# A change to a kernel

A Trainium2 kernel in Tile for eight cores. Each change is traced through the code before it is run; then its result is given, and at the end why.

## The inputs

From the reference program:

~~~python
kernel_name = 'mk_conv_preact_d2_conv_nchw256_4bc721'
~~~

The reference program's inputs, by name, type and shape, before any split over the cores:

~~~text
x: bfloat16 [8, 256, 64, 64]
L0_conv_w_qkv: bfloat16 [768, 256, 1, 1]
L0_conv_w_dw: bfloat16 [768, 1, 5, 5]
L0_conv_w_pw: bfloat16 [768, 8, 1, 1]
L0_conv_w_proj: bfloat16 [256, 512, 1, 1]
L1_conv_weight: bfloat16 [256, 256, 3, 3]
L1_conv_bias: bfloat16 [256]
~~~

## The kernel

This version passes the check below.

~~~python
import numpy as np
import ml_dtypes
import concourse.bass as bass
from concourse import mybir
from concourse.libnrt import PhysicalAddress
from concourse.replica_groups import get_dma_mask_from_physical, logical_to_physical_core_id
BF = mybir.dt.bfloat16
F16 = mybir.dt.float16
F32 = mybir.dt.float32
ALU = mybir.AluOpType
ACTF = mybir.ActivationFunctionType
E = mybir.EngineType
GN_EPS = 1e-5
ATT_EPS = 1e-15
POOLY = (2, 5)
def input_shard_spec():
    return {"x": (("core_a", "core_b", "hbm"), None, None, None)}
def _constants():
    p = np.arange(128)
    parts = []
    offs = {}
    def put(name, a):
        full = np.zeros((128, a.shape[1]), np.float32)
        full[: a.shape[0]] = a
        offs[name] = (sum(q.shape[1] for q in parts), a.shape[1])
        parts.append(full)
    put("ident", np.eye(128))
    gA = (p // 64) * 8 + p % 8
    put("mask1", (gA[:, None] == gA[None, :]).astype(np.float32))
    put("mask2", ((p[:, None] // 32 == p[None, :] // 32) & (p[:, None] % 4 == p[None, :] % 4)).astype(np.float32))
    put("sel2", (p[:, None] // 4 == np.arange(32)[None, :]).astype(np.float32))
    c64 = np.arange(64)
    put("selA", (c64[None, :] % 16 == gA[:, None]).astype(np.float32))
    put("selB", (c64[None, :] % 16 == p[:, None] // 8).astype(np.float32))
    for kind, g in enumerate((gA, p // 8)):
        for par in range(2):
            put(f"bc{kind}{par}", (p[:, None] % 32 == 16 * par + g[None, :]).astype(np.float32))
    q = np.arange(64)
    e = [((q[:, None] == q[None, :] // 8) & (q[None, :] % 8 == d)).astype(np.float32) for d in range(8)]
    s = [(q[:, None] == 8 * o + q[None, :] // 8).astype(np.float32) for o in range(8)]
    c2 = np.concatenate(e + s, 1).astype(ml_dtypes.bfloat16)
    cb = np.concatenate(parts, 1).astype(ml_dtypes.bfloat16)
    g8 = (p[:, None] // 8 == p[None, :] // 8).astype(np.float32) / 8
    s2 = (p[:, None] // 4 == np.arange(32)[None, :]).astype(np.float32)
    cf = np.concatenate([g8, s2], 1).astype(np.float32)
    return cb, offs, cf, c2
def kernel(tc, ins, outs):
    nc = tc.nc
    x, out = ins["x"], outs[0]
    wq_d, wd_d, wp_d = ins["L0_conv_w_qkv"], ins["L0_conv_w_dw"], ins["L0_conv_w_pw"]
    wj_d, w3_d, b3_d = ins["L0_conv_w_proj"], ins["L1_conv_weight"], ins["L1_conv_bias"]
    cb, offs, cf, c2 = _constants()
    cb_d = nc.inline_tensor(cb, name="cbf16")
    cf_d = nc.inline_tensor(cf, name="cf32")
    c2_d = nc.inline_tensor(c2, name="c2bf16")
    I32 = mybir.dt.int32
    alt = [0]
    def evac(o, i, relu=False, eng=None):
        if eng is None:
            alt[0] += 1
            eng = "v" if alt[0] % 2 else "s"
        if eng == "v":
            if relu:
                nc.vector.tensor_scalar(o, i, 0.0, None, ALU.max)
            else:
                nc.vector.tensor_copy(o, i)
        else:
            nc.scalar.activation(o, i, ACTF.Relu if relu else ACTF.Copy)
    keep = tc.sbuf_pool(name="keep", bufs=1)
    with keep as kp:
        CB = kp.tile([128, cb.shape[1]], BF, name="CB")
        CF = kp.tile([128, cf.shape[1]], F32, name="CF")
        xt = kp.tile([128, 2, 64, 64], BF, name="xt")
        W3 = kp.tile([128, 2, 9, 256], F16, name="W3")
        bias = kp.tile([128, 2], F32, name="bias")
        b16 = kp.tile([128, 2], BF, name="b16")
        WX = kp.tile([128, 4, 256], BF, name="WX")
        WPA = kp.tile([128, 2, 256], BF, name="WPA")
        WPB = kp.tile([128, 8, 256], BF, name="WPB")
        DEN = kp.tile([128, 4, 2, 32], BF, name="DEN")
        epsA = kp.tile([128, 1], F32, name="epsA")
        st1 = kp.tile([128, 2, 5, 6], F32, name="st1")
        sa1 = kp.tile([128, 2, 2], F32, name="sa1")
        mv1 = kp.tile([128, 2, 2], F32, name="mv1")
        st2 = kp.tile([128, 2, 2, 8], F32, name="st2")
        def C(name):
            o, w = offs[name]
            return CB[:, o:o + w]
        def xload(eng, kt, hf):
            eng.dma_start(out=xt[:, kt, hf * 16:(hf + 1) * 16, :], in_=x[0, kt * 128:(kt + 1) * 128, hf * 16:(hf + 1) * 16, :])
        xload(nc.scalar, 0, 3)
        xload(nc.sync, 0, 0)
        xload(nc.scalar, 0, 2)
        for kt, hf in ((0, 1), (1, 0), (1, 3), (1, 2), (1, 1)):
            xload(nc.sync, kt, hf)
        nc.vector.memset(epsA[:], ATT_EPS)
        nc.gpsimd.memset(DEN[:], 0.0)
        G1 = CF[:, 0:128]
        G4K = kp.tile([128, 128], F32, name="G4K")[:]
        def group_norm_affine(ps, w, sums, tag, n):
            nc.tensor.matmul(ps, lhsT=w, rhs=sums, start=True, stop=True)
            sm = kp.tile([128, 12], F32, name=f"sm{tag}")
            t, v, y, nm = (sm[:, 2 * i:2 * i + n] for i in (2, 3, 4, 5))
            g = sm[:, 0:2 * n]
            nc.vector.tensor_copy(g, ps)
            nc.vector.tensor_tensor(t, g[:, 0:n], g[:, 0:n], ALU.mult)
            nc.vector.scalar_tensor_tensor(v, g[:, n:2 * n], GN_EPS, t, ALU.add, ALU.subtract)
            nc.vector.tensor_scalar(v, v, GN_EPS, None, ALU.max)
            nc.vector.tensor_scalar(y.bitcast(I32), v.bitcast(I32), 1, None, ALU.logical_shift_right)
            nc.vector.tensor_scalar(y.bitcast(I32), y.bitcast(I32), -1, 0x5F375A86, ALU.mult, ALU.add)
            for _ in range(2):
                nc.vector.tensor_tensor(t, y, y, ALU.mult)
                nc.vector.scalar_tensor_tensor(t, t, -0.5, v, ALU.mult, ALU.mult)
                nc.vector.scalar_tensor_tensor(y, t, 1.5, y, ALU.add, ALU.mult)
            return g[:, 0:n], y, nm
        cwp = tc.sbuf_pool(name="cw", bufs=1, side="right")
        cw = cwp.__enter__()
        with tc.sbuf_pool(name="ph1", bufs=1) as p1, tc.sbuf_pool(name="big", bufs=10) as bg, \
                tc.psum_pool(name="ps", bufs=1) as pp:
            def pa(name):
                return pp.tile([128, 2, 512], F32, name=name, tag="pa", bufs=2)
            def pb(name, dt=F32):
                return pp.tile([128, 512 if dt == F32 else 1024], dt, name=name, tag="pb", bufs=4)
            def big(name, shape, dt=BF):
                return bg.tile(shape, dt, name=name, tag="big")
            WqT = cw.tile([128, 2, 6, 128], BF, name="WqT")
            WT = cw.tile([128, 48, 5, 8, 4], BF, name="WT")
            D = [cw.tile([128, 8, 8, 68], BF, name=f"D{i}") for i in range(4)]
            w3n = p1.tile([128, 256, 9], BF, name="w3n")
            dwT = cw.tile([128, 48, 5, 4], BF, name="dwT")
            pwT = cw.tile([128, 48, 8], BF, name="pwT")
            S = {}
            blocks = [(0, 0), (0, 1), (1, 0), (2, 0), (1, 1), (2, 1)]
            for b in blocks:
                S[b] = big(f"S{b[0]}{b[1]}", [128, 8, 8, 68])
            X = big("X", [128, 4386])
            Y = big("Y", [128, 4386])
            wqn = X[:, 0:1536].rearrange("p (t i) -> p t i", t=6)
            dw8 = X[0:8, 1536:3936].rearrange("p (s g e) -> p s g e", s=3, g=32)
            wjb = Y[:, 0:2048].rearrange("p (t f r) -> p t f r", t=2, r=4)
            CB2 = Y[0:64, 2048:3072].rearrange("p (t f) -> p t f", f=64)
            pwn = Y[0:32, 3072:3264]
            pT = Y[0:64, 3264:3360].rearrange("p (s g) -> p s g", s=3)
            wjn = Y[:, 3360:4384].rearrange("p (t f) -> p t f", t=2)
            Q = {}
            def midx(s, h):
                return s * 2 + h
            nc.gpsimd.dma_start(out=CB[:, 0:128], in_=cb_d[:, 0:128])
            nc.gpsimd.dma_start(out=CF[:], in_=cf_d[:, :])
            nc.sync.dma_start(out=wqn, in_=wq_d[:, :, 0, 0].rearrange("(t p) i -> p t i", p=128))
            nc.sync.dma_start(out=pwn, in_=wp_d[:, :, 0, 0].rearrange("(g f) c -> g (f c)", f=24))
            nc.sync.dma_start(out=CB2, in_=c2_d[:, :].rearrange("p (t f) -> p t f", f=64))
            dw5 = wd_d[:, 0, :, :].rearrange("(g s c) a b -> s c g (a b)", s=3, c=8)
            for s in range(3):
                nc.sync.dma_start(out=dw8[:, s], in_=dw5[s])
            nc.sync.dma_start(out=CB[:, 128:], in_=cb_d[:, 128:])
            nc.sync.dma_start(out=wjn, in_=wj_d[:, :, 0, 0].rearrange("(t p) f -> p t f", p=128))
            nc.sync.dma_start(out=b16[:], in_=b3_d[:].rearrange("(t p) -> p t", p=128))
            w3v = w3_d[:].rearrange("(t p) i a b -> t p (i a b)", p=128)
            nc.sync.dma_start(out=w3n[:].rearrange("p i a -> p (i a)"), in_=w3v[0])
            for b in blocks:
                v = S[b][:].rearrange("p r k x -> p (r k) x")
                nc.gpsimd.memset(v[:, :, 0:2], 0.0)
                nc.gpsimd.memset(v[:, :, 66:68], 0.0)
            for i, t in enumerate(D):
                nc.gpsimd.memset(t[:, :, 7 * (i % 2), :], 0.0)
            sink = p1.tile([128, 1536], BF, name="sink")[:]
            nc.gpsimd.tensor_scalar(G4K, G1, 1.0 / 4096, None, ALU.mult)
            order = tc.manual_schedule(engines={E.Activation, E.DVE, E.PE, E.SP})
            order.__enter__()
            nc.scalar.activation(sink[:, 0:1], epsA[:], ACTF.Ln)
            for kt in range(2):
                xin = xt[:, kt, 40:64, :].rearrange("p a b -> p (a b)")
                nc.scalar.activation(sink[:], xin, ACTF.Copy, scale=1.0 / 4096, accum_out=sa1[:, 0, kt:kt + 1])
                nc.scalar.activation(sink[:], xin, ACTF.Square, scale=1.0 / 64, accum_out=sa1[:, 1, kt:kt + 1])
            for (kt, c) in ((0, 0), (0, 1), (0, 2), (0, 3), (0, 4), (1, 0), (1, 1), (1, 4), (1, 2), (1, 3)):
                nc.vector.bn_stats(st1[:, kt, c, :], xt[:, kt, c * 8:(c + 1) * 8, :].rearrange("p a b -> p (a b)"))
                if (kt, c) == (1, 2):
                    nc.vector.bn_aggr(mv1[:, :, 0], st1[:, 0].rearrange("p a b -> p (a b)"))
            nc.vector.bn_aggr(mv1[:, :, 1], st1[:, 1].rearrange("p a b -> p (a b)"))
            msq = kp.tile([128, 2], F32, name="msq")
            nc.vector.tensor_tensor(msq[:], mv1[:, 0, :], mv1[:, 0, :], ALU.mult)
            nc.vector.tensor_tensor(mv1[:, 1, :], mv1[:, 1, :], msq[:], ALU.add)
            sums1 = kp.tile([128, 4], F32, name="sums1")
            nc.vector.scalar_tensor_tensor(sums1[:], mv1[:].rearrange("p a k -> p (a k)"), 5.0 / 8, sa1[:].rearrange("p a k -> p (a k)"), ALU.mult, ALU.add)
            ps1 = pb("gnps")
            mu, rs, nm = group_norm_affine(ps1[:, 0:4], G1, sums1[:], "1", 2)
            xn = [big(f"xn{kt}", [128, 8, 8, 64]) for kt in range(2)]
            for rp in range(4):
                for kt in range(2):
                    xv = xt[:, kt].rearrange("p (k r) x -> p k (r x)", r=8)[:, :, rp * 128:(rp + 1) * 128]
                    nc.vector.tensor_scalar(xn[kt][:].rearrange("p k r x -> p k (r x)")[:, :, rp * 128:(rp + 1) * 128], xv, mu[:, kt:kt + 1], rs[:, kt:kt + 1], ALU.subtract, ALU.mult)
            for kt in range(2):
                t = pb("tq", BF)
                for ti in range(6):
                    nc.tensor.transpose(t[:, ti * 128:(ti + 1) * 128], wqn[:, ti, kt * 128:(kt + 1) * 128], C("ident"))
                v = t[:, 0:768].rearrange("p (g q s c) -> p s g c q", g=4, q=8, s=3)
                w = WqT[:, kt].rearrange("p m (g c q) -> p (m g) c q", g=2, c=8)
                for s in range(3):
                    evac(w[:, s * 4:s * 4 + 4], v[:, s], eng="s")
            t = pb("tpt", BF)
            for s in range(3):
                nc.tensor.transpose(t[0:64, s * 32:s * 32 + 32], pwn[:, s * 64:s * 64 + 64], C("ident")[0:32, 0:32])
            evac(pT.rearrange("p s g -> p (s g)"), t[0:64, 0:96], eng="s")
            t = pb("tpw")
            for o in range(8):
                for gp in range(2):
                    nc.tensor.matmul(t[gp * 64:gp * 64 + 64, o * 48:o * 48 + 48].rearrange("p (m q) -> p m q", q=8), lhsT=CB2[:, 8 + o, :], rhs=pT.rearrange("p s (h g q) -> p g (s h) q", h=2, g=2)[:, gp], start=True, stop=True)
            evac(pwT[:].rearrange("p i o -> p o i"), t[:, 0:384].rearrange("p (o i) -> p o i", o=8), eng="s")
            dwv = dw8.rearrange("p s (h g q) (a b) -> p g (s h) q a b", h=2, g=2, a=5)
            for ry in range(4):
                t = pb("tdw")
                for gp in range(2):
                    for dy in range(5):
                        nc.tensor.matmul(t[gp * 64:gp * 64 + 64, 0:240].rearrange("p (m q x) -> p m q x", m=6, q=8), lhsT=CB2[0:8, ry + dy, :], rhs=dwv[:, gp, :, :, dy, :], start=(dy == 0), stop=(dy == 4))
                evac(dwT[:, :, :, ry], t[:, 0:240].rearrange("p (i x) -> p i x", i=48), eng="s")
            for m0_ in (0, 16, 32):
                for dx in range(5):
                    (nc.vector if m0_ == 0 else nc.gpsimd).tensor_tensor(WT[:, m0_:m0_ + 16, dx, :, :], dwT[:, m0_:m0_ + 16, dx, None, :].to_broadcast([128, 16, 8, 4]), pwT[:, m0_:m0_ + 16, :, None].to_broadcast([128, 16, 8, 4]), ALU.mult)
            def qkv(s, h):
                m = midx(s, h)
                for rp in range(4):
                    t = pa("qk")
                    for r2 in range(2):
                        for kt in range(2):
                            nc.tensor.matmul(t[:, r2, :].rearrange("p (k x) -> p k x", k=8), lhsT=WqT[:, kt, m, :], rhs=xn[kt][:, :, 2 * rp + r2, :], start=(kt == 0), stop=(kt == 1))
                    evac(S[s, h][:, 2 * rp:2 * rp + 2, :, 2:66].rearrange("p r k x -> p (r k) x"), t[:].rearrange("p r (k x) -> p (r k) x", k=8))
            qkv(0, 0)
            dq = [0]
            def relayout(s, h, pool=POOLY):
                ds = []
                sv = S[s, h][:].rearrange("p r k x -> p r (k x)")
                for cp in range(2):
                    d = D[dq[0] % 4]
                    dq[0] += 1
                    dv = d[:].rearrange("(i y) g k x -> y i g (k x)", y=8)
                    for yy in range(8):
                        eng = nc.gpsimd if yy in pool else nc.sync
                        if cp == 0:
                            src = sv[:, (yy - 2) % 8]
                            if yy >= 2:
                                eng.dma_start(out=dv[yy], in_=src)
                            else:
                                eng.dma_start(out=dv[yy][:, :, 68:544], in_=src[:, 0:476])
                        else:
                            src = sv[:, (yy + 2) % 8]
                            if yy < 6:
                                eng.dma_start(out=dv[yy], in_=src)
                            else:
                                eng.dma_start(out=dv[yy][:, :, 0:476], in_=src[:, 68:544])
                    ds.append(d)
                return ds
            DD = {}
            DD[0, 0] = relayout(0, 0, ())
            qkv(0, 1)
            DD[0, 1] = relayout(0, 1, ())
            qkv(1, 0)
            qkv(2, 0)
            order.__exit__(None, None, None)
            order = tc.manual_schedule(engines={E.PE, E.SP})
            order.__enter__()
            for ot in range(2):
                nc.gpsimd.tensor_copy(wjb[:, ot], wjn[:, ot, 256:512][:, :, None].to_broadcast([128, 256, 4]))
            for h in range(2):
                t = pb("tj", BF)
                for ot in range(2):
                    src = wjn[:, ot, h * 128:(h + 1) * 128].rearrange("p (g q e) -> p g e q", g=2, q=8)
                    wja = cw.tile([128, 2, 8, 8], BF, name="wja", bufs=2)
                    nc.gpsimd.tensor_copy(wja[:], src)
                    nc.tensor.transpose(t[:, ot * 128:(ot + 1) * 128], wja[:].rearrange("p g a b -> p (g a b)"), C("ident"))
                evac(WPA[:, h, :], t[:, 0:256], eng="s")
            for blk in range(8):
                h, gqh, gp = blk // 4, (blk // 2) % 2, blk % 2
                t = pb("tj2", BF)
                for ot in range(2):
                    c0 = (16 * h + gp * 8 + gqh * 4) * 8
                    nc.tensor.transpose(t[:, ot * 128:(ot + 1) * 128], wjb[:, ot, c0:c0 + 32, :].rearrange("p a b -> p (a b)"), C("ident"))
                evac(WPB[:, blk, :], t[:, 0:256], eng="s")
            A = {}
            def conv5(s, h, last=False):
                m = midx(s, h)
                a = big(f"A{s}{h}", [128, 4, 2, 512])
                A[s, h] = a
                for n in range(4):
                    cp, gqh = (n % 2, n // 2) if last else (n // 2, n % 2)
                    d = DD[s, h][cp]
                    if True:
                        t = pa("c5")
                        for dx in range(5):
                            for j in range(4):
                                for gp in range(2):
                                    nc.tensor.matmul(
                                        t[32 * j:32 * j + 32, gp, :].rearrange("p (k x) -> p k x", k=8),
                                        lhsT=WT[gp * 64:gp * 64 + 64, m * 8 + gqh * 4 + j, dx, :, :].rearrange("p o r -> p (o r)"),
                                        rhs=d[gp * 64:gp * 64 + 64, gqh * 4 + j, :, dx:dx + 64],
                                        start=(dx == 0), stop=(dx == 4))
                        evac(a[:, gqh * 2:gqh * 2 + 2, cp, :], t[:], relu=(s == 0))
                    yield
            def transposed(res, name, src_fn, relu, ones, n):
                w = 129 if ones else 128
                kt_ = big(name, [128, n, w])
                res.append(kt_)
                if ones:
                    nc.gpsimd.memset(kt_[:, :, 128:129], 1.0)
                for c0 in range(0, n, 8):
                    cn = min(8, n - c0)
                    t = pb("tt", BF)
                    for c in range(cn):
                        nc.tensor.transpose(t[:, c * 128:(c + 1) * 128], src_fn(c0 + c), C("ident"))
                    evac(kt_[:, c0:c0 + cn, 0:128], t[:, 0:cn * 128].rearrange("p (c f) -> p c f", f=128), relu=relu)
                    yield
            kcs = p1.tile([128, 16], F32, name="kcs")
            fold_bd = [p1.tile([128, 128], BF, name=f"bd{i}") for i in range(2)]
            fold_t1 = [p1.tile([128, 128], BF, name=f"t1{i}") for i in range(2)]
            def den_weights(i, sel, kc):
                for par in range(2):
                    nc.vector.tensor_scalar(DEN[:, i, par, 16 * par:16 * par + 16], C(sel)[:, 0:16], kc, None, ALU.mult)
            def attn_plain(h):
                def src(s):
                    v = S[s, h][:].rearrange("p r k x -> p (r k x)")
                    return lambda c: v[:, 128 * c:128 * c + 128]
                res = []
                yield from transposed(res, f"kT{h}", src(1), True, False, 34)
                yield from transposed(res, f"vT{h}", src(2), False, True, 34)
                kT, vT = res
                acc = pb("acc")
                for c in range(34):
                    nc.tensor.matmul(acc[:, 0:129], lhsT=kT[:, c, :], rhs=vT[:, c, 0:129], start=(c == 0), stop=(c == 33))
                bd, t1 = fold_bd[h], fold_t1[h]
                nc.vector.tensor_tensor(bd[:], acc[:, 0:128], C("mask1"), ALU.mult)
                kc = kcs[:, h:h + 1]
                nc.vector.tensor_copy(kc, acc[:, 128:129])
                den_weights(h, "selA", kc)
                yield
                t = pb("ft")
                nc.tensor.matmul(t[:, 0:128], lhsT=bd[:], rhs=C("ident"), start=True, stop=True)
                nc.scalar.activation(t1[:], t[:, 0:128], ACTF.Copy)
                yield
                t = pb("fw")
                nc.tensor.matmul(t[:, 0:256], lhsT=t1[:], rhs=WPA[:, h, :], start=True, stop=True)
                nc.scalar.activation(WX[:, h, :], t[:, 0:256], ACTF.Copy)
                yield
            AT = {}
            def agg_src(s, h):
                v = A[s, h][:].rearrange("p b c f -> p b (c f)")
                return lambda i: v[:, i // 8, (i % 8) * 128:(i % 8) * 128 + 128]
            def agg_k(h):
                AT[h] = []
                yield from transposed(AT[h], f"kTa{h}", agg_src(1, h), True, False, 32)
            def agg_v(h):
                yield from transposed(AT[h], f"vTa{h}", agg_src(2, h), False, True, 32)
            def agg_fold(h):
                kT, vT = AT[h]
                kq = pb("kq")
                bd = p1.tile([128, 4, 128], BF, name="bda", bufs=1)
                kc = kcs[:, 2 + h * 4:6 + h * 4]
                for b2 in range(2):
                    acc = pb("acc").rearrange("p (b f) -> p b f", b=2)
                    for b in range(2):
                        for c in range(8):
                            i = (2 * b2 + b) * 8 + c
                            nc.tensor.matmul(acc[:, b, 0:129], lhsT=kT[:, i, :], rhs=vT[:, i, 0:129], start=(c == 0), stop=(c == 7))
                    nc.vector.tensor_copy(kc[:, 2 * b2:2 * b2 + 2], acc[:, :, 128])
                    nc.vector.tensor_tensor(bd[:, 2 * b2:2 * b2 + 2], acc[:, :, 0:128], C("mask2")[:, None, :].to_broadcast([128, 2, 128]), ALU.mult)
                    yield
                for blk in range(4):
                    nc.tensor.matmul(kq[blk * 32:blk * 32 + 32, 0:1], lhsT=CF[:, 128:160], rhs=kc[:, blk:blk + 1], start=True, stop=True)
                t = pb("ft")
                for blk in range(4):
                    nc.tensor.matmul(t[:, blk * 32:blk * 32 + 32], lhsT=bd[:, blk], rhs=C("sel2"), start=True, stop=True)
                t1 = fold_t1[h]
                kd = kcs[:, 10 + h:11 + h]
                nc.vector.tensor_copy(kd, kq[:, 0:1])
                den_weights(2 + h, "selB", kd)
                nc.scalar.activation(t1[:], t[:, 0:128], ACTF.Copy)
                yield
                t = pb("fw")
                for blk in range(4):
                    nc.tensor.matmul(t[blk * 32:blk * 32 + 32, 0:256], lhsT=t1[:, blk * 32:blk * 32 + 32], rhs=WPB[:, h * 4 + blk, :], start=True, stop=True)
                nc.scalar.activation(WX[:, 2 + h, :], t[:, 0:256], ACTF.Copy)
                yield
            def q_back(h):
                Q[h] = big(f"Q{h}", [128, 8, 512])
                v = A[0, h][:].rearrange("(q y) b c f -> y b q c f", y=4)
                for blk in range(4):
                    for ry in range(4):
                        dst = Q[h][blk * 32:blk * 32 + 32, :, :].rearrange("p (c y) f -> y p c f", c=2)[ry]
                        (nc.sync if ry % 2 else nc.gpsimd).dma_start(out=dst, in_=v[ry, blk])
            def w3_prep(ot):
                for kt in range(2):
                    for t0, tn in ((0, 5), (5, 4)):
                        t = pb("t3", BF)
                        for tp in range(tn):
                            nc.tensor.transpose(t[:, tp * 128:(tp + 1) * 128], w3n[:, kt * 128:(kt + 1) * 128, t0 + tp], C("ident"))
                        nc.vector.tensor_scalar(W3[:, kt, t0:t0 + tn, ot * 128:(ot + 1) * 128], t[:, 0:tn * 128].rearrange("p (c f) -> p c f", f=128), 65504.0, -65504.0, ALU.min, ALU.max)
                        yield
            def attn_out_weights(i):
                h, kind = i % 2, i // 2
                q = [S[0, h][:, r, :, 2:66] if kind == 0 else Q[h][:, r, :].rearrange("p (k x) -> p k x", k=8) for r in range(8)]
                den = pb("den")
                for par in range(2):
                    for ct in range(4):
                        nc.tensor.matmul(den[32 * ct:32 * ct + 32, :].rearrange("p (k x) -> p k x", k=8), lhsT=DEN[:, i, par, :], rhs=q[2 * ct + par], start=(par == 0), stop=(par == 1))
                lnt = p1.tile([128, 512], F32, name="lnt", bufs=1)
                rec = p1.tile([128, 512], BF, name="rec", bufs=2)
                nc.scalar.activation(lnt[:], den[:], ACTF.Ln, bias=epsA[:, 0:1])
                nc.scalar.activation(rec[:], lnt[:], ACTF.Exp, scale=-1.0)
                if i == 3:
                    yield
                yield
                for par in range(2):
                    for ct in range(4):
                        r = 2 * ct + par
                        t = pb("bc")
                        nc.tensor.matmul(t[:], lhsT=C(f"bc{kind}{par}")[32 * ct:32 * ct + 32], rhs=rec[32 * ct:32 * ct + 32, :], start=True, stop=True)
                        if ct % 2:
                            c = p1.tile([128, 512], BF, name="bcs", bufs=2)
                            nc.scalar.activation(c[:], t[:], ACTF.Copy)
                            nc.vector.tensor_tensor(q[r], c[:].rearrange("p (k x) -> p k x", k=8), q[r], ALU.mult)
                        else:
                            nc.vector.tensor_tensor(q[r], t[:].rearrange("p (k x) -> p k x", k=8), q[r], ALU.mult)
                    yield
            def relu_q(h):
                v = S[0, h][:].rearrange("p r k x -> p (r k x)")
                nc.vector.tensor_scalar(v, v, 0.0, None, ALU.max)
            def run(*gens):
                gens = list(gens)
                while gens:
                    gens = [g for g in gens if next(g, 0) != 0]
            def chain(*gens):
                for g in gens:
                    yield from g
            def some(g, n):
                for _ in range(n):
                    if next(g, 0) == 0:
                        return
                    yield
            qkv(1, 1)
            qkv(2, 1)
            run(conv5(0, 0))
            DD[1, 0] = relayout(1, 0)
            q_back(0)
            run(conv5(0, 1), w3_prep(0))
            DD[2, 0] = relayout(2, 0)
            q_back(1)
            nc.sync.dma_start(out=w3n[:].rearrange("p i a -> p (i a)"), in_=w3v[1])
            run(attn_plain(0))
            relu_q(0)
            p1s = attn_plain(1)
            run(conv5(1, 0), some(p1s, 5))
            DD[1, 1] = relayout(1, 1)
            run(conv5(2, 0), p1s)
            DD[2, 1] = relayout(2, 1)
            relu_q(1)
            run(chain(agg_k(0), agg_v(0)), attn_out_weights(0))
            run(conv5(1, 1), chain(agg_fold(0), attn_out_weights(1)))
            run(conv5(2, 1, last=True), chain(agg_k(1), attn_out_weights(2)))
            run(agg_v(1))
            nc.scalar.activation(sink[:, 0:1], epsA[:], ACTF.Ln)
            w31 = w3_prep(1)
            run(agg_fold(1), chain(some(iter(()), 1), some(w31, 2)))
            cwp.__exit__(None, None, None)
            xpp = tc.sbuf_pool(name="xpp", bufs=1, side="right", reuse_waits="tile")
            xp = xpp.__enter__().tile([128, 2, 66, 68], F16, name="xp")
            for kt in range(2):
                nc.gpsimd.memset(xp[:, kt, 0, :], 0.0)
                nc.gpsimd.memset(xp[:, kt, 65, :], 0.0)
                nc.gpsimd.memset(xp[:, kt, 1:65, 0:2], 0.0)
                nc.gpsimd.memset(xp[:, kt, 1:65, 66:68], 0.0)
            rhs = [[S[0, 0][:, r, :, 2:66], S[0, 1][:, r, :, 2:66], Q[0][:, r, :], Q[1][:, r, :]] for r in range(8)]
            aow3 = attn_out_weights(3)
            PJ = {}
            def proj_mm(r, ot, i):
                if i == 0:
                    if PJ.get(ot, (None, 2))[1] == 2:
                        PJ[ot] = [pa("pj"), 0]
                    PJ[r, ot] = PJ[ot][0][:, PJ[ot][1], :]
                    PJ[ot][1] += 1
                t = PJ[r, ot]
                nc.tensor.matmul(t.rearrange("p (k x) -> p k x", k=8) if i < 2 else t, lhsT=WX[:, i, ot * 128:(ot + 1) * 128], rhs=rhs[r][i], start=(i == 0), stop=(i == 3))
            def proj_out(r, ot):
                t = PJ[r, ot]
                xv = xt[:, ot].rearrange("p (k r) x -> p r k x", r=8)[:, r]
                nc.vector.scalar_tensor_tensor(xv, t.rearrange("p (k x) -> p k x", k=8), 1.0, xv, ALU.mult, ALU.add, accum_out=st2[:, 0, ot, r:r + 1])
                nc.scalar.activation(sink[:, 0:512].rearrange("p (k x) -> p k x", k=8), xv, ACTF.Square, accum_out=st2[:, 1, ot, r:r + 1])
            def proj(r, ot):
                for i in range(4):
                    proj_mm(r, ot, i)
                proj_out(r, ot)
            fin = []
            def norm2(kt, ps2=None):
                sums2 = kp.tile([128, 2], F32, name=f"sums2{kt}")
                nc.vector.tensor_reduce(sums2[:], st2[:, :, kt, :], mybir.AxisListType.X, ALU.add)
                ps2 = pb("gnps2") if ps2 is None else ps2
                mu, rs, nm = group_norm_affine(ps2[:, 0:2], G4K, sums2[:], f"2{kt}", 1)
                def dve(r0, r1):
                    nc.vector.tensor_scalar(xp[:, kt, 1 + r0:1 + r1, 2:66], xt[:, kt, r0:r1, :], mu, rs, ALU.subtract, ALU.mult)
                dve(0, 9)
                dve(9, 17)
                def rest():
                    nc.vector.scalar_tensor_tensor(nm, mu, -1.0, rs, ALU.mult, ALU.mult)
                    dve(17, 33)
                    for r0, r1 in ((33, 49), (49, 64)):
                        nc.scalar.activation(xp[:, kt, 1 + r0:1 + r1, 2:66], xt[:, kt, r0:r1, :], ACTF.Identity, scale=rs, bias=nm)
                fin.append(rest)
            rows = (0, 2, 4, 6, 1, 3, 5, 7)
            def first_parts():
                for r in rows[:4]:
                    for i in range(3):
                        proj_mm(r, 0, i)
                    yield
            run(aow3, first_parts(), w31)
            for r in rows[:4]:
                proj_mm(r, 0, 3)
                proj_out(r, 0)
            for r in rows[4:]:
                proj(r, 0)
            order.__exit__(None, None, None)
            order = tc.manual_schedule(engines={E.PE, E.DVE})
            order.__enter__()
            for r in rows[:3]:
                proj(r, 1)
            norm2(0)
            for r in rows[3:]:
                proj(r, 1)
            fin[0]()
        with tc.sbuf_pool(name="ph2", bufs=1, reuse_waits="tile") as p2, tc.psum_pool(name="ps2", bufs=1, reuse_waits="tile") as pp:
            rc = p2.tile([128, 7, 8, 2, 512], BF, name="rc")
            ost = p2.tile([128, 8, 2, 512], BF, name="ost")
            units = [(c, 0, 2) for c in range(7)] + [(7, 0, 1), (7, 1, 2)]
            T = {}
            def conv3(u, kt):
                c, o0, o1 = units[u]
                if kt == 0:
                    T[u] = pp.tile([128, 2, 512], F32, name="c3", tag="pa", bufs=3)
                for ot in range(o0, o1):
                    for tp in range(9):
                        dy, dx = tp // 3, tp % 3
                        nc.tensor.matmul(T[u][:, ot, :].rearrange("p (a b) -> p a b", a=8), lhsT=W3[:, kt, tp, ot * 128:(ot + 1) * 128], rhs=xp[:, kt, 8 * c + dy:8 * c + dy + 8, 1 + dx:65 + dx], start=(kt == 0 and tp == 0), stop=(kt == 1 and tp == 8))
            conv3(0, 0)
            norm2(1, pp.tile([128, 512], F32, name="gnps3", tag="pb", bufs=1))
            fin[1]()
            conv3(1, 0)
            conv3(0, 1)
            order.__exit__(None, None, None)
            nc.vector.tensor_copy(bias[:], b16[:])
            with tc.collective(replica_groups=[list(range(8))], shared_outs=[rc[:]], sems=len(units)) as cc:
                for u, (c, o0, o1) in enumerate(units):
                    if u > 1:
                        conv3(u, 0)
                    if u > 0:
                        conv3(u, 1)
                    t = T[u]
                    q16 = p2.tile([128, 2, 512], F16, name="q16", bufs=2)
                    for ot in range(o0, o1):
                        nc.vector.tensor_scalar(q16[:, ot], t[:, ot], 65504.0, -65504.0, ALU.min, ALU.max)
                        nc.vector.scalar_tensor_tensor(ost[:, c, ot, :], q16[:, ot, :], bias[:, ot:ot + 1], xt[:, ot, 8 * c:8 * c + 8, :].rearrange("p a b -> p (a b)"), ALU.add, ALU.add)
                    for arm in tc.SwitchCoreId([E.Pool, E.SP]):
                        rank = arm.logical % 8
                        base = arm.logical - rank
                        if rank == 0:
                            if u == 0:
                                cc.wait_entry_barrier(synchronizes=[rc[:]])
                            tot = 0
                            for r in range(1, 8):
                                tp_ = logical_to_physical_core_id(base + r)
                                tot += bin(get_dma_mask_from_physical(tp_, arm.pa.phys)).count("1")
                            for ot in range(o0, o1):
                                nc.sync.dma_start(out=out[0, ot * 128:(ot + 1) * 128, 8 * c:8 * c + 8, :].rearrange("p a b -> p (a b)"), in_=ost[:, c, ot, :])
                            cc.wait_inc(cc.sems[u], tot, acquire=[rc[:, :, c, o0:o1]])
                            for ot in range(o0, o1):
                                nc.sync.dma_start(out=out[1:8, ot * 128:(ot + 1) * 128, 8 * c:8 * c + 8, :].rearrange("r p a b -> p r (a b)"), in_=rc[:, :, c, ot, :])
                        else:
                            tp_ = logical_to_physical_core_id(base)
                            pa_ = PhysicalAddress.from_phys(tp_, node_id=arm.pa.node_id)
                            mask = get_dma_mask_from_physical(arm.pa.phys, pa_.phys)
                            cc.remote_dma(rc[:, rank - 1, c, o0:o1], ost[:, c, o0:o1], remote_sem=cc.sems[u], pid=pa_.pnc, routing_id=pa_.rid, dma_engine_mask=mask)
        xpp.__exit__(None, None, None)
~~~

## The check

Each version is built for the chip and then run in the instruction-level simulator with its race detector on. The run must end, and the outputs must be finite and agree with the reference within bounds. A version can fail by a data race, a semaphore race, a deadlock, NaN or inf, wrong values, a read of memory that it has not written, or a refusal by the build. The simulator fills memory that was never written with NaN and refuses most reads of bytes that still belong to an earlier tile. Tile gives a tile its slot at its first write; tiles of one tag take their slots in the order in which the code first writes them, while other ready work may be reordered; a deadlock over slots is found when the kernel is built.

## Change 1, to the kernel above

~~~diff
--- before.py
+++ after.py
@@ -198,6 +198,23 @@
                 w = WqT[:, kt].rearrange("p m (g c q) -> p (m g) c q", g=2, c=8)
                 for s in range(3):
                     evac(w[:, s * 4:s * 4 + 4], v[:, s], eng="s")
+            def qkv(s, h):
+                m = midx(s, h)
+                for rp in range(4):
+                    if rp % 2 == 0:
+                        t2 = pa("qk")
+                        ts = [t2[:, 0, :], t2[:, 1, :]]
+                    else:
+                        ts = [pb("qk")[:] for r2 in range(2)]
+                    for r2 in range(2):
+                        for kt in range(2):
+                            nc.tensor.matmul(ts[r2].rearrange("p (k x) -> p k x", k=8), lhsT=WqT[:, kt, m, :], rhs=xn[kt][:, :, 2 * rp + r2, :], start=(kt == 0), stop=(kt == 1))
+                    if rp % 2 == 0:
+                        evac(S[s, h][:, 2 * rp:2 * rp + 2, :, 2:66].rearrange("p r k x -> p (r k) x"), t2[:].rearrange("p r (k x) -> p (r k) x", k=8))
+                    else:
+                        for r2 in range(2):
+                            evac(S[s, h][:, 2 * rp + r2, :, 2:66], ts[r2].rearrange("p (k x) -> p k x", k=8))
+            qkv(0, 0)
             t = pb("tpt", BF)
             for s in range(3):
                 nc.tensor.transpose(t[0:64, s * 32:s * 32 + 32], pwn[:, s * 64:s * 64 + 64], C("ident")[0:32, 0:32])
@@ -217,15 +234,6 @@
             for m0_ in (0, 16, 32):
                 for dx in range(5):
                     (nc.vector if m0_ == 0 else nc.gpsimd).tensor_tensor(WT[:, m0_:m0_ + 16, dx, :, :], dwT[:, m0_:m0_ + 16, dx, None, :].to_broadcast([128, 16, 8, 4]), pwT[:, m0_:m0_ + 16, :, None].to_broadcast([128, 16, 8, 4]), ALU.mult)
-            def qkv(s, h):
-                m = midx(s, h)
-                for rp in range(4):
-                    t = pa("qk")
-                    for r2 in range(2):
-                        for kt in range(2):
-                            nc.tensor.matmul(t[:, r2, :].rearrange("p (k x) -> p k x", k=8), lhsT=WqT[:, kt, m, :], rhs=xn[kt][:, :, 2 * rp + r2, :], start=(kt == 0), stop=(kt == 1))
-                    evac(S[s, h][:, 2 * rp:2 * rp + 2, :, 2:66].rearrange("p r k x -> p (r k) x"), t[:].rearrange("p r (k x) -> p (r k) x", k=8))
-            qkv(0, 0)
             dq = [0]
             def relayout(s, h, pool=POOLY):
                 ds = []
@@ -259,23 +267,28 @@
             order.__exit__(None, None, None)
             order = tc.manual_schedule(engines={E.PE, E.SP})
             order.__enter__()
-            for ot in range(2):
-                nc.gpsimd.tensor_copy(wjb[:, ot], wjn[:, ot, 256:512][:, :, None].to_broadcast([128, 256, 4]))
-            for h in range(2):
-                t = pb("tj", BF)
+            def proj_weights():
                 for ot in range(2):
-                    src = wjn[:, ot, h * 128:(h + 1) * 128].rearrange("p (g q e) -> p g e q", g=2, q=8)
-                    wja = cw.tile([128, 2, 8, 8], BF, name="wja", bufs=2)
-                    nc.gpsimd.tensor_copy(wja[:], src)
-                    nc.tensor.transpose(t[:, ot * 128:(ot + 1) * 128], wja[:].rearrange("p g a b -> p (g a b)"), C("ident"))
-                evac(WPA[:, h, :], t[:, 0:256], eng="s")
-            for blk in range(8):
-                h, gqh, gp = blk // 4, (blk // 2) % 2, blk % 2
-                t = pb("tj2", BF)
-                for ot in range(2):
-                    c0 = (16 * h + gp * 8 + gqh * 4) * 8
-                    nc.tensor.transpose(t[:, ot * 128:(ot + 1) * 128], wjb[:, ot, c0:c0 + 32, :].rearrange("p a b -> p (a b)"), C("ident"))
-                evac(WPB[:, blk, :], t[:, 0:256], eng="s")
+                    nc.gpsimd.tensor_copy(wjb[:, ot], wjn[:, ot, 256:512][:, :, None].to_broadcast([128, 256, 4]))
+                for h in range(2):
+                    t = pb("tj", BF)
+                    for ot in range(2):
+                        src = wjn[:, ot, h * 128:(h + 1) * 128].rearrange("p (g q e) -> p g e q", g=2, q=8)
+                        wja = cw.tile([128, 2, 8, 8], BF, name="wja", bufs=2)
+                        nc.gpsimd.tensor_copy(wja[:], src)
+                        nc.tensor.transpose(t[:, ot * 128:(ot + 1) * 128], wja[:].rearrange("p g a b -> p (g a b)"), C("ident"))
+                    evac(WPA[:, h, :], t[:, 0:256], eng="s")
+                    yield
+                for b2 in range(4):
+                    t = pb("tj2", BF)
+                    for b in range(2):
+                        blk = 2 * b2 + b
+                        h, gqh, gp = blk // 4, (blk // 2) % 2, blk % 2
+                        for ot in range(2):
+                            c0 = (16 * h + gp * 8 + gqh * 4) * 8
+                            nc.tensor.transpose(t[:, (b * 2 + ot) * 128:(b * 2 + ot + 1) * 128], wjb[:, ot, c0:c0 + 32, :].rearrange("p a b -> p (a b)"), C("ident"))
+                    evac(WPB[:, 2 * b2:2 * b2 + 2, :].rearrange("p b f -> p (b f)"), t[:, 0:512], eng="s")
+                    yield
             A = {}
             def conv5(s, h, last=False):
                 m = midx(s, h)
@@ -405,8 +418,8 @@
                 rec = p1.tile([128, 512], BF, name="rec", bufs=2)
                 nc.scalar.activation(lnt[:], den[:], ACTF.Ln, bias=epsA[:, 0:1])
                 nc.scalar.activation(rec[:], lnt[:], ACTF.Exp, scale=-1.0)
-                if i == 3:
-                    yield
+                yield
+                yield
                 yield
                 for par in range(2):
                     for ct in range(4):
@@ -437,28 +450,28 @@
                     yield
             qkv(1, 1)
             qkv(2, 1)
-            run(conv5(0, 0))
+            run(conv5(0, 0), proj_weights())
             DD[1, 0] = relayout(1, 0)
             q_back(0)
-            run(conv5(0, 1), w3_prep(0))
+            pl0 = attn_plain(0)
+            run(conv5(0, 1), pl0)
             DD[2, 0] = relayout(2, 0)
             q_back(1)
+            relu_q(0)
+            pl1 = attn_plain(1)
+            w30 = w3_prep(0)
+            run(some(pl1, 5), w30)
             nc.sync.dma_start(out=w3n[:].rearrange("p i a -> p (i a)"), in_=w3v[1])
-            run(attn_plain(0))
-            relu_q(0)
-            p1s = attn_plain(1)
-            run(conv5(1, 0), some(p1s, 5))
+            ao0 = attn_out_weights(0)
+            run(conv5(1, 0), some(pl1, 4), some(ao0, 4))
             DD[1, 1] = relayout(1, 1)
-            run(conv5(2, 0), p1s)
+            run(conv5(2, 0), chain(pl1, agg_k(0)), ao0)
             DD[2, 1] = relayout(2, 1)
             relu_q(1)
-            run(chain(agg_k(0), agg_v(0)), attn_out_weights(0))
-            run(conv5(1, 1), chain(agg_fold(0), attn_out_weights(1)))
-            run(conv5(2, 1, last=True), chain(agg_k(1), attn_out_weights(2)))
-            run(agg_v(1))
-            nc.scalar.activation(sink[:, 0:1], epsA[:], ACTF.Ln)
-            w31 = w3_prep(1)
-            run(agg_fold(1), chain(some(iter(()), 1), some(w31, 2)))
+            ao1 = attn_out_weights(1)
+            run(agg_v(0), some(ao1, 4))
+            run(conv5(1, 1), agg_fold(0), ao1)
+            run(conv5(2, 1, last=True), agg_k(1), attn_out_weights(2))
             cwp.__exit__(None, None, None)
             xpp = tc.sbuf_pool(name="xpp", bufs=1, side="right", reuse_waits="tile")
             xp = xpp.__enter__().tile([128, 2, 66, 68], F16, name="xp")
@@ -467,15 +480,22 @@
                 nc.gpsimd.memset(xp[:, kt, 65, :], 0.0)
                 nc.gpsimd.memset(xp[:, kt, 1:65, 0:2], 0.0)
                 nc.gpsimd.memset(xp[:, kt, 1:65, 66:68], 0.0)
+            run(agg_v(1))
+            nc.scalar.activation(sink[:, 0:1], epsA[:], ACTF.Ln)
+            w31 = w3_prep(1)
+            run(agg_fold(1), some(w31, 2))
             rhs = [[S[0, 0][:, r, :, 2:66], S[0, 1][:, r, :, 2:66], Q[0][:, r, :], Q[1][:, r, :]] for r in range(8)]
             aow3 = attn_out_weights(3)
             PJ = {}
             def proj_mm(r, ot, i):
                 if i == 0:
-                    if PJ.get(ot, (None, 2))[1] == 2:
-                        PJ[ot] = [pa("pj"), 0]
-                    PJ[r, ot] = PJ[ot][0][:, PJ[ot][1], :]
-                    PJ[ot][1] += 1
+                    n = rows.index(r)
+                    if ot == 1 and n not in (3, 4, 5, 6):
+                        PJ[r, ot] = pb("pj")[:]
+                    else:
+                        if n % 2 == ot:
+                            PJ[ot] = pa("pj")
+                        PJ[r, ot] = PJ[ot][:, (n - ot) % 2, :]
                 t = PJ[r, ot]
                 nc.tensor.matmul(t.rearrange("p (k x) -> p k x", k=8) if i < 2 else t, lhsT=WX[:, i, ot * 128:(ot + 1) * 128], rhs=rhs[r][i], start=(i == 0), stop=(i == 3))
             def proj_out(r, ot):
@@ -519,10 +539,15 @@
             order = tc.manual_schedule(engines={E.PE, E.DVE})
             order.__enter__()
             for r in rows[:3]:
-                proj(r, 1)
+                for i in range(4):
+                    proj_mm(r, 1, i)
             norm2(0)
             for r in rows[3:]:
-                proj(r, 1)
+                for i in range(4):
+                    proj_mm(r, 1, i)
+                proj_out(rows[rows.index(r) - 3], 1)
+            for r in rows[5:]:
+                proj_out(r, 1)
             fin[0]()
         with tc.sbuf_pool(name="ph2", bufs=1, reuse_waits="tile") as p2, tc.psum_pool(name="ps2", bufs=1, reuse_waits="tile") as pp:
             rc = p2.tile([128, 7, 8, 2, 512], BF, name="rc")
~~~

### Trace

1. The hunks, in order.
 - `qkv` and the call `qkv(0, 0)` move up, before the `tpt` transposes. Odd `rp` now uses two `pb("qk")` banks and two evacuations in place of one `pa` tile.
 - The projection-weight block becomes the generator `proj_weights`, with two `blk` per `tj2` tile (`t[:, 0:512]`).
 - `attn_out_weights` yields three times after `rec` for every `i`.
 - The run list is reordered. This touches tag "big" (10 slots), `pb` (4), `pa` (2), `D`, `w3n`, `rec`, `lnt`, `DEN` and `kcs`.
 - `cwp.__exit__` and the `xp` memsets move ahead of `agg_v(1)` and `agg_fold(1)`.
 - `proj_mm` puts rows n = 0, 1, 2, 7 of `ot == 1` in `pb`, the others in `pa`.
 - The `ot == 1` tail delays `proj_out` by three rows.

2. Early `qkv(0, 0)`: does it read anything not yet written? `midx`, `pa`, `pb`, `S` and `xn` are defined above it. Its operands are `WqT`, evacuated by the loop just above for kt = 0 and 1 and all three `s`, and `xn`, written by the `rp`/`kt` loop. The rows `2 * rp + r2` run 0..7: rp=0 covers 0 and 1 in one pa tile, rp=1 covers 2 and 3 in two pb tiles, rp=3 covers 6 and 7. Every row of S[0,0] columns 2:66 is evacuated once; borders come from the gpsimd memsets. Each 512-fp32 group fills its own bank half of a two-bank tile, or its own pb bank, so no `start` clears another open group.

3. Can the full manual order (Activation, DVE, PE, SP) block there? The pb sequence is gnps, tq, tq, qk, qk, qk, qk, tpt, and so on. The fifth waits for gnps, read by `nc.vector.tensor_copy(g, ps)`; the sixth for the first tq, read on ACT; tpt for the second qk. Every freeing read stands earlier in the code than the write waiting on it, so queue edges and slot edges point the same way. The WT products now follow the qkv evacuations but still follow dwT and pwT. No cycle.

4. `proj_weights`: are offsets right? For b = 0 the transposes fill columns 0:128 and 128:256; for b = 1, 256:384 and 384:512. The copy into `WPB[:, 2*b2:2*b2+2, :]` flattened is 512 wide, blk-major then ot-major, equal to the old layout. The BF tile has 1024 columns, so 512 fit. The transposes are unit step and even length and start on 4-byte boundaries, which the Trainium skill's PSUM page gives as the form landing at its own addresses. WPA and WPB are complete when `run(conv5(0, 0), proj_weights())` returns, since `run` goes on until every generator ends. First readers, the `fw` matmuls, come later.

5. Slots of "big" at the start. Ten are taken by six S, X, Y, xn0, xn1. A00 is first written in conv5(0,0); X's last reader is the dw matmul loop, earlier on PE, and xn is done after `qkv(2, 1)`. Y lasts to the last `tj2` transpose. The conv5 evacuation before that does not need Y, so one slot suffices.

6. Does `run(conv5(0, 1), pl0)` exceed ten? Before it: six S, A00, Q0. A01 makes 9, kT0 makes 10, vT0 would be the 11th. A00's last readers are the `q_back(0)` DMAs, which need only A00 and Q0; Q0 got its slot first. On SP they follow `relayout(1, 0)`, whose D0/D1 writes wait for conv5(0,0), already earlier on PE. So A00 frees without any later PE work and vT0 gets its slot. Closed by `q_back(0)` standing before the run.

7. Later slots. Q1 comes after pl0 ended, so kT0 and vT0 go after their `acc`. S10 frees after relayout(1,0) and kT0; S20 after relayout(2,0). In `run(conv5(1, 0), some(pl1, 4), some(ao0, 4))`: S00, S01, S11, S21, Q0, Q1, kT1, A10, vT1 make 9. Then `relayout(1, 1)` lets S11 go, so A20 makes 9 again; pl1 ends before `agg_k(0)` in the `chain`, and kTa0 enters with kT1 and vT1 gone. Afterwards the count falls. `relayout(2, 1)` reads S21 before any reuse.

8. Do split generators skip a producer? `some(pl1, 5)` takes the five kT1 groups (34 in eights), `some(pl1, 4)` four vT1 groups, and the remainder follows. ao0 reads DEN[:,0], written by pl0, and S00 after `relu_q(0)`. ao1 starts after `relu_q(1)` and after pl1 wrote DEN[:,1]. `agg_fold(0)` starts after `agg_v(0)`, so `AT[0]` has two entries. ao2 follows `agg_fold(0)`; aow3 follows `agg_fold(1)`. Each ao finishes before the next starts, so `lnt` and `rec` never need more than their bufs.

9. `w3n`: w30 runs to the end in `run(some(pl1, 5), w30)`, then the `w3v[1]` load is issued. Its write over PE's reads is a tracked dependency, and those PE reads wait on no later SP DMA. relayout(1,1), behind it on SP, precedes conv5(1,1). D0/D1 and D2/D3 alternate with the consuming conv5 always before the overwriting relayout.

10. Early exit of `cw`: is any cw tile used after it? Its tiles are WqT, WT, D, dwT, pwT and wja. The last use is conv5(2,1), whose run precedes the exit. `agg_v`, `agg_fold`, `w3_prep` and aow3 use keep, p1, big and PSUM tiles. xp is 2*66*68*2 = 17952 bytes against more than 53000 in cw, and `reuse_waits="tile"` holds the gpsimd memsets for the old readers. Those readers precede agg_v(1) on PE, so a memset waiting on Pool cannot block itself.

11. `proj_mm` indices. ot=0: n=0, 2, 4, 6 open a pa tile, odd n takes half 1. `first_parts` holds two tiles; n=4 waits for proj_out of n=0 and 1, issued earlier. ot=1: n=3 opens, (3-1)%2 = 0; n=4 gives 1; n=5 opens, 0; n=6 gives 1. `rows` is assigned before the first call.

12. Tail under PE/DVE order. pb holds n=0, 1, 2; gnps2 takes the fourth slot and is freed by the copy in norm2(0). DVE then runs proj_out 0 after n=3, 1 after n=4, 2 after n=5, 3 after n=6, 4 after n=7, then 5, 6, 7. That is eight, each once. n=7 needs a fifth pb slot, freed by gnps2 or proj_out 0, both earlier on DVE and depending on matmuls earlier on PE. Does norm2(0) wait on PE work that waits on it? Its sums need ot=0 only; the three pending rows need no DVE output. norm2(1), in the next PSUM pool, comes after all ot=1 `st2` writes. Closed.

13. Weighing. No fault was reached. The riskiest new access is vT0's slot during conv5(0,1), closed by the earlier `q_back(0)`; next is the pb occupancy in the tail, closed by gnps2's prompt copy. The forecast is that the version passes; remaining doubt lies in slot decisions of the builder that the printed lines do not show.

Verdict before the run: it passes the check (chance of passing: 84 in 100).

### Result

The version passed the check.

## Why change 1 passed

A near version deadlocked:

~~~text
concourse.bass_interp.DeadlockException: Deadlock detected!
Tile gnps2_2532 (needed by I-2533, InstMatmult from kernel.py::101) is waiting for a slot of tag 'pb' of pool 'ps' (bufs=4); all of that tag's slots are held by pj_2510, pj_2515, pj_2520, pj_2525.
If the tiles on a line above must be live at the same time, raise bufs= for their tag or give some of them another tag.
Core 0, ins I-2535, InstTensorCopy from kernel.py::105 deadlocked waiting for instruction I-2533, InstMatmult from kernel.py::101 to complete in instruction I-2535
[cut]
~~~

From that version to this one:

~~~diff
--- before.py
+++ after.py
@@ -464,5 +464,5 @@
             nc.sync.dma_start(out=w3n[:].rearrange("p i a -> p (i a)"), in_=w3v[1])
             ao0 = attn_out_weights(0)
-            run(conv5(1, 0), some(chain(pl1, iter(())), 4), some(ao0, 4))
+            run(conv5(1, 0), some(pl1, 4), some(ao0, 4))
             DD[1, 1] = relayout(1, 1)
             run(conv5(2, 0), chain(pl1, agg_k(0)), ao0)
@@ -491,10 +491,10 @@
                 if i == 0:
                     n = rows.index(r)
-                    if ot == 1 and n < 4:
+                    if ot == 1 and n not in (3, 4, 5, 6):
                         PJ[r, ot] = pb("pj")[:]
                     else:
-                        if n % 2 == 0:
+                        if n % 2 == ot:
                             PJ[ot] = pa("pj")
-                        PJ[r, ot] = PJ[ot][:, n % 2, :]
+                        PJ[r, ot] = PJ[ot][:, (n - ot) % 2, :]
                 t = PJ[r, ot]
                 nc.tensor.matmul(t.rearrange("p (k x) -> p k x", k=8) if i < 2 else t, lhsT=WX[:, i, ot * 128:(ot + 1) * 128], rhs=rhs[r][i], start=(i == 0), stop=(i == 3))
@@ -539,13 +539,13 @@
             order = tc.manual_schedule(engines={E.PE, E.DVE})
             order.__enter__()
-            for r in rows[:4]:
+            for r in rows[:3]:
                 for i in range(4):
                     proj_mm(r, 1, i)
             norm2(0)
-            for r in rows[4:]:
+            for r in rows[3:]:
                 for i in range(4):
                     proj_mm(r, 1, i)
-                proj_out(rows[rows.index(r) - 4], 1)
-            for r in rows[4:]:
+                proj_out(rows[rows.index(r) - 3], 1)
+            for r in rows[5:]:
                 proj_out(r, 1)
             fin[0]()
~~~

The tightest place is the `pb` tag, four slots, at the tail under `tc.manual_schedule(engines={E.PE, E.DVE})`. `norm2(0)` writes `pb("gnps2")` on PE and copies it out on DVE.

In this version only rows n = 0, 1, 2 of `ot == 1` precede it. The line `if ot == 1 and n not in (3, 4, 5, 6)` gives them three `pb` slots, so gnps2 takes the fourth. The copy `nc.vector.tensor_copy(g, ps)` frees it. The only later `pb` row, n = 7, can take a slot released by that copy or by `proj_out(rows[rows.index(r) - 3], 1)`, both earlier on DVE than anything that needs n = 7.

The near version used `n < 4` and `for r in rows[:4]` before `norm2(0)`. Its message shows four `pj` tiles holding all `pb` slots while `gnps2_2532` waits. Their readers, the `proj_out` calls, stand after `norm2(0)` in the DVE order, and InstTensorCopy I-2535 there waits for matmul I-2533, which needs the slot: a cycle. The deciding rule, that a slot is held until its tile's last reader, is the one the message applies.

The hunk on `some(chain(pl1, iter(())), 4)` is not named by the message; its effect alone was not run.

On a chip. No chip run of this version is shown, and a pass in the simulator leaves that open.

The trace in hindsight. The forecast was right. Step 12 decided it: three `pj` tiles plus gnps2 fill `pb`, and n = 7's slot is freed by DVE work already queued. Step 11's indices recount correctly: n = 3 and 5 open `pa` tiles, n = 4 and 6 take half 1.

One false step, 3: "tpt for the second qk". The tpt tile is the eighth of `pb`, so with four slots it waits for one of the four before it, likely the fourth, which is the first qk. Nothing turns on it, since that tile too is evacuated earlier in the code. Step 12's "need no DVE output" holds only for work still to come: the rows' `rhs` were scaled on DVE earlier, in `attn_out_weights`.

Step 7's count of nine stands. It leaves out S20 because `relayout(2, 0)`, issued before that run, is its last reader, as the step says.

The pass settles the step 13 doubt over slot decisions of the builder.

To carry over. When evacuations are delayed under a fixed engine order, count the tag's tiles still held at each new first write, and check that the reader freeing a slot stands before the work that waits for it on that engine.
